# Finer release of the gathered-row buffer in the edge-aggregation loop: hand-over between the tensor engine, the gather issuer and the set-up memsets

A Trainium2 kernel in raw Bass, reviewed for correctness before it was run.

## The reference

~~~python
import numpy as np
import jax
import jax.numpy as jnp
def _softmax(x, axis=-1):
    return jax.nn.softmax(x, axis=axis)
def _gelu(x):
    return jax.nn.gelu(x, approximate=True)
def _silu(x):
    return jax.nn.silu(x)
def _sigmoid(x):
    return jax.nn.sigmoid(x)
def _layernorm(x, axis=-1, eps=1e-05):
    m = jnp.mean(x, axis=axis, keepdims=True)
    v = jnp.var(x, axis=axis, keepdims=True)
    return (x - m) / jnp.sqrt(v + eps)
def _scatter_add(tgt, idx, src, axis=0):
    return tgt.at[idx].add(src)
def _segment_sum(src, seg, n):
    return jax.ops.segment_sum(src, seg, n)
kernel_name = 'mk_gps_d1_gnn_r8_ab289f'
def setup_inputs(seed: int=0):
    np.random.seed(seed)
    _w = jnp.asarray
    def _rec_inputs():
        import jax
        import jax.numpy as jnp
        _gk = jax.random.key(seed)
        x = -0.0002117 + 1 * jax.random.normal(jax.random.fold_in(_gk, 1), (6250, 256), jnp.float32)
        src = jax.random.randint(jax.random.fold_in(_gk, 2), (100000,), 0, 6250, jnp.int32)
        dst = jnp.minimum((6250 * jax.random.uniform(jax.random.fold_in(_gk, 3), (100000,)) ** 2.0).astype(jnp.int32), 49999)
        _o = jnp.argsort(dst, stable=True)
        src = src[_o]
        dst = dst[_o]
        return (x, src, dst)
    x, src, dst = _rec_inputs()
    def _L0_gnn_setup():
        import jax, jax.numpy as jnp
        import numpy as np
        N_NODES = 12500
        N_EDGES = 400000
        D_IN = 256
        D_OUT = 256
        LEAKY_SLOPE = 0.01
        key = jax.random.key(seed)
        ks = jax.random.split(key, 8)
        s_in = 1.0 / np.sqrt(D_IN)
        s_out = 1.0 / np.sqrt(D_OUT)
        return {'features': jax.random.normal(ks[0], (N_NODES, D_IN), dtype=jnp.float32), 'indices': jax.random.randint(ks[1], (2, N_EDGES), 0, N_NODES, dtype=jnp.int64), 'W_layer': jax.random.uniform(ks[2], (D_OUT, D_IN), jnp.float32, -s_in, s_in), 'b_layer': jax.random.uniform(ks[3], (D_OUT,), jnp.float32, -s_in, s_in), 'w_a1': jax.random.uniform(ks[4], (1, D_OUT), jnp.float32, -s_out, s_out), 'b_a1': jax.random.uniform(ks[5], (1,), jnp.float32, -s_out, s_out), 'w_a2': jax.random.uniform(ks[6], (1, D_OUT), jnp.float32, -s_out, s_out), 'b_a2': jax.random.uniform(ks[7], (1,), jnp.float32, -s_out, s_out)}
    _L0_gnn_all = _L0_gnn_setup()
    _L0_gnn_in = {k: v for k, v in _L0_gnn_all.items() if k in ('W_layer', 'b_layer', 'w_a1', 'b_a1', 'w_a2', 'b_a2')}
    del _L0_gnn_all
    def _L0_mix_setup():
        import jax, jax.numpy as jnp
        import numpy as np
        D_MODEL = 256
        NUM_HEADS = 8
        DEPTH = D_MODEL // NUM_HEADS
        B, L = (32, 512)
        def _feature_map(x):
            return jax.nn.elu(x) + 1.0
        key = jax.random.key(seed)
        ks = jax.random.split(key, 9)
        sc = 1.0 / np.sqrt(D_MODEL)
        return {'x': jax.random.normal(ks[0], (B, L, D_MODEL), dtype=jnp.float32), 'wq': jax.random.normal(ks[1], (D_MODEL, D_MODEL), dtype=jnp.float32) * sc, 'bq': jnp.zeros((D_MODEL,), dtype=jnp.float32), 'wk': jax.random.normal(ks[2], (D_MODEL, D_MODEL), dtype=jnp.float32) * sc, 'bk': jnp.zeros((D_MODEL,), dtype=jnp.float32), 'wv': jax.random.normal(ks[3], (D_MODEL, D_MODEL), dtype=jnp.float32) * sc, 'bv': jnp.zeros((D_MODEL,), dtype=jnp.float32), 'wo': jax.random.normal(ks[4], (D_MODEL, D_MODEL), dtype=jnp.float32) * sc, 'bo': jnp.zeros((D_MODEL,), dtype=jnp.float32)}
    _L0_mix_all = _L0_mix_setup()
    _L0_mix_in = {k: v for k, v in _L0_mix_all.items() if k in ('wq', 'bq', 'wk', 'bk', 'wv', 'bv', 'wo', 'bo')}
    del _L0_mix_all
    def _L0_ffn_setup():
        import jax, jax.numpy as jnp
        import numpy as np
        DIM = 256
        H = 8
        D = 64
        G = 64
        INNER = H * D
        SCALE = D ** (-0.5)
        key = jax.random.key(seed)
        ks = jax.random.split(key, 12)
        B, N = (4, 2048)
        x = jax.random.normal(ks[0], (B, N, DIM), dtype=jnp.float32)
        s = lambda fan_in: 1.0 / np.sqrt(fan_in)
        W_fx = jax.random.normal(ks[1], (DIM, INNER), dtype=jnp.float32) * s(DIM)
        b_fx = jnp.zeros((INNER,), dtype=jnp.float32)
        W_x = jax.random.normal(ks[2], (DIM, INNER), dtype=jnp.float32) * s(DIM)
        b_x = jnp.zeros((INNER,), dtype=jnp.float32)
        A = jax.random.normal(ks[3], (G, D), dtype=jnp.float32)
        Q, _ = jnp.linalg.qr(A.T)
        W_slice = Q[:, :G].astype(jnp.float32)
        b_slice = jnp.zeros((G,), dtype=jnp.float32)
        W_q = jax.random.normal(ks[4], (D, D), dtype=jnp.float32) * s(D)
        W_k = jax.random.normal(ks[5], (D, D), dtype=jnp.float32) * s(D)
        W_v = jax.random.normal(ks[6], (D, D), dtype=jnp.float32) * s(D)
        W_out = jax.random.normal(ks[7], (INNER, DIM), dtype=jnp.float32) * s(INNER)
        b_out = jnp.zeros((DIM,), dtype=jnp.float32)
        temperature = jnp.ones((1, H, 1, 1), dtype=jnp.float32) * 0.5
        return {'x': x, 'W_fx': W_fx, 'b_fx': b_fx, 'W_x': W_x, 'b_x': b_x, 'W_slice': W_slice, 'b_slice': b_slice, 'W_q': W_q, 'W_k': W_k, 'W_v': W_v, 'W_out': W_out, 'b_out': b_out, 'temperature': temperature}
    _L0_ffn_all = _L0_ffn_setup()
    _L0_ffn_in = {k: v for k, v in _L0_ffn_all.items() if k in ('W_fx', 'b_fx', 'W_x', 'b_x', 'W_slice', 'b_slice', 'W_q', 'W_k', 'W_v', 'W_out', 'b_out', 'temperature')}
    del _L0_ffn_all
    return {'x': x, 'src': src, 'dst': dst, 'L0_gnn_W_layer': _L0_gnn_in['W_layer'], 'L0_gnn_b_layer': _L0_gnn_in['b_layer'], 'L0_gnn_w_a1': _L0_gnn_in['w_a1'], 'L0_gnn_b_a1': _L0_gnn_in['b_a1'], 'L0_gnn_w_a2': _L0_gnn_in['w_a2'], 'L0_gnn_b_a2': _L0_gnn_in['b_a2'], 'L0_mix_wq': _L0_mix_in['wq'], 'L0_mix_bq': _L0_mix_in['bq'], 'L0_mix_wk': _L0_mix_in['wk'], 'L0_mix_bk': _L0_mix_in['bk'], 'L0_mix_wv': _L0_mix_in['wv'], 'L0_mix_bv': _L0_mix_in['bv'], 'L0_mix_wo': _L0_mix_in['wo'], 'L0_mix_bo': _L0_mix_in['bo'], 'L0_ffn_W_fx': _L0_ffn_in['W_fx'], 'L0_ffn_b_fx': _L0_ffn_in['b_fx'], 'L0_ffn_W_x': _L0_ffn_in['W_x'], 'L0_ffn_b_x': _L0_ffn_in['b_x'], 'L0_ffn_W_slice': _L0_ffn_in['W_slice'], 'L0_ffn_b_slice': _L0_ffn_in['b_slice'], 'L0_ffn_W_q': _L0_ffn_in['W_q'], 'L0_ffn_W_k': _L0_ffn_in['W_k'], 'L0_ffn_W_v': _L0_ffn_in['W_v'], 'L0_ffn_W_out': _L0_ffn_in['W_out'], 'L0_ffn_b_out': _L0_ffn_in['b_out'], 'L0_ffn_temperature': _L0_ffn_in['temperature']}
def reference(x, src, dst, L0_gnn_W_layer, L0_gnn_b_layer, L0_gnn_w_a1, L0_gnn_b_a1, L0_gnn_w_a2, L0_gnn_b_a2, L0_mix_wq, L0_mix_bq, L0_mix_wk, L0_mix_bk, L0_mix_wv, L0_mix_bv, L0_mix_wo, L0_mix_bo, L0_ffn_W_fx, L0_ffn_b_fx, L0_ffn_W_x, L0_ffn_b_x, L0_ffn_W_slice, L0_ffn_b_slice, L0_ffn_W_q, L0_ffn_W_k, L0_ffn_W_v, L0_ffn_W_out, L0_ffn_b_out, L0_ffn_temperature):
    import jax
    import jax.numpy as jnp
    def _L0_gnn_ref(features, indices, W_layer, b_layer, w_a1, b_a1, w_a2, b_a2):
        import jax, jax.numpy as jnp
        import numpy as np
        N_NODES = 12500
        N_EDGES = 400000
        D_IN = 256
        D_OUT = 256
        LEAKY_SLOPE = 0.01
        n = features.shape[0]
        h = features @ W_layer.T + b_layer
        a1 = (h @ w_a1.T + b_a1)[:, 0]
        a2 = (h @ w_a2.T + b_a2)[:, 0]
        row = indices[0]
        col = indices[1]
        v = jax.nn.leaky_relu(a1[row] + a2[col], negative_slope=LEAKY_SLOPE)
        m = jax.ops.segment_max(v, row, num_segments=n)
        ev = jnp.exp(v - m[row])
        s = jax.ops.segment_sum(ev, row, num_segments=n)
        att = ev / s[row]
        out = jax.ops.segment_sum(att[:, None] * h[col], row, num_segments=n)
        return out
    def _L0_mix_ref(x, wq, bq, wk, bk, wv, bv, wo, bo):
        import jax, jax.numpy as jnp
        import numpy as np
        D_MODEL = 256
        NUM_HEADS = 8
        DEPTH = D_MODEL // NUM_HEADS
        B, L = (32, 512)
        def _feature_map(x):
            return jax.nn.elu(x) + 1.0
        b, l, _ = x.shape
        q = (x @ wq + bq).reshape(b, l, NUM_HEADS, DEPTH)
        k = (x @ wk + bk).reshape(b, l, NUM_HEADS, DEPTH)
        v = (x @ wv + bv).reshape(b, l, NUM_HEADS, DEPTH)
        q = _feature_map(q)
        k = _feature_map(k)
        kv = jnp.einsum('blhd,blhe->bhde', k, v)
        k_sum = jnp.sum(k, axis=1)
        qkv = jnp.einsum('blhd,bhde->blhe', q, kv)
        normalizer = jnp.einsum('blhd,bhd->blh', q, k_sum) + 1e-06
        out = qkv / normalizer[..., None]
        out = out.reshape(b, l, D_MODEL)
        return out @ wo + bo
    def _L0_ffn_ref(x, W_fx, b_fx, W_x, b_x, W_slice, b_slice, W_q, W_k, W_v, W_out, b_out, temperature):
        import jax, jax.numpy as jnp
        import numpy as np
        DIM = 256
        H = 8
        D = 64
        G = 64
        INNER = H * D
        SCALE = D ** (-0.5)
        B, N, _ = x.shape
        fx_mid = (x @ W_fx + b_fx).reshape(B, N, H, D).transpose(0, 2, 1, 3)
        x_mid = (x @ W_x + b_x).reshape(B, N, H, D).transpose(0, 2, 1, 3)
        temp = jnp.clip(temperature, 0.1, 5.0)
        slice_weights = jax.nn.softmax((x_mid @ W_slice + b_slice) / temp, axis=-1)
        slice_norm = slice_weights.sum(axis=2)
        slice_token = jnp.einsum('bhnc,bhng->bhgc', fx_mid, slice_weights)
        slice_token = slice_token / (slice_norm[..., None] + 1e-05)
        q = slice_token @ W_q
        k = slice_token @ W_k
        v = slice_token @ W_v
        attn = jax.nn.softmax(jnp.einsum('bhgc,bhkc->bhgk', q, k) * SCALE, axis=-1)
        out_slice = jnp.einsum('bhgk,bhkc->bhgc', attn, v)
        out_x = jnp.einsum('bhgc,bhng->bhnc', out_slice, slice_weights)
        out_x = out_x.transpose(0, 2, 1, 3).reshape(B, N, INNER)
        return out_x @ W_out + b_out
    edge_index = jnp.stack([src, dst])
    xn = _layernorm(x, axis=-1)
    x = x + _L0_gnn_ref(xn, edge_index, L0_gnn_W_layer, L0_gnn_b_layer, L0_gnn_w_a1, L0_gnn_b_a1, L0_gnn_w_a2, L0_gnn_b_a2) + _L0_mix_ref(xn[None], L0_mix_wq, L0_mix_bq, L0_mix_wk, L0_mix_bk, L0_mix_wv, L0_mix_bv, L0_mix_wo, L0_mix_bo)[0]
    x = x + _L0_ffn_ref(_layernorm(x, axis=-1)[None], L0_ffn_W_fx, L0_ffn_b_fx, L0_ffn_W_x, L0_ffn_b_x, L0_ffn_W_slice, L0_ffn_b_slice, L0_ffn_W_q, L0_ffn_W_k, L0_ffn_W_v, L0_ffn_W_out, L0_ffn_b_out, L0_ffn_temperature)[0]
    return x
_drawn_inputs = setup_inputs
def setup_inputs(seed=0):
    import zlib
    import numpy as np
    out = dict(_drawn_inputs(seed))
    spreads = {'L0_mix_bq': (0.0, 2.0),
     'L0_mix_bk': (0.0, 2.0),
     'L0_mix_bv': (0.0, 0.1),
     'L0_mix_bo': (0.0, 0.1),
     'L0_ffn_b_fx': (0.0, 0.1),
     'L0_ffn_b_x': (0.0, 0.8),
     'L0_ffn_b_slice': (0.0, 2.0),
     'L0_ffn_b_out': (0.0, 0.1),
     'L0_ffn_temperature': (0.5, 0.6)}
    factors = {'L0_gnn_w_a1': 3.868,
     'L0_mix_wq': 8.0,
     'L0_mix_wk': 5.018,
     'L0_mix_wv': 3.007,
     'L0_ffn_W_x': 8.0,
     'L0_ffn_W_slice': 8.0,
     'L0_ffn_W_q': 8.0,
     'L0_ffn_W_k': 8.0}
    for name, (base, spread) in spreads.items():
        noise = np.random.default_rng([zlib.crc32(name.encode()), seed]).standard_normal(out[name].shape)
        drawn = base * np.exp(spread * noise) if base else spread * noise
        out[name] = jnp.asarray(drawn.astype(out[name].dtype))
    for name, factor in factors.items():
        out[name] = (out[name] * factor).astype(out[name].dtype)
    return out
~~~

## The kernel before

This version passed the check below.

Parts that the change does not touch are left out, as marked.

~~~python
from contextlib import ExitStack
import concourse.bass as bass
from concourse import mybir
F32 = mybir.dt.float32
I32 = mybir.dt.int32
BF16 = mybir.dt.bfloat16
F16 = mybir.dt.float16
ALU = mybir.AluOpType
ACT = mybir.ActivationFunctionType
AX = mybir.AxisListType.X
N = 6250
D = 256
E = 100000
R = 125
RP = 126
T = N // R
DC = D // 128
JW = 784
JF = E // 128
BW = 56
NB = JW // BW
SB = 7
NS = JW // SB
SPB = BW // SB
HW = BW // 2
GPB = SPB // 2
GS = 8
GC = 1024 // 128
TW = D + 2
Q = 17
PQ = 2 * Q - 1
PAIR = PQ * 128 // GS
OWN_G, SHARED_G = (Q - 1) * 128 // GS, 128 // GS
REACH = OWN_G + SHARED_G
MOST_G = (E + NB * T * (GS - 1)) // GS
FULL = T // 2
ITEMS = 2 * (FULL + min(FULL, MOST_G // (REACH + 1)) + max(0, MOST_G - FULL * (REACH + 1)) // PAIR)
U = 3
LU = 2 * U
TAIL = T % LU or LU
ITEMS += (TAIL - ITEMS) % LU
DUMP = ITEMS // 2 * PAIR
OWN = 16384.0
SLOTS = 3
EMPTY_W, EMPTY_K = 671, 6
assert 128 * EMPTY_W * EMPTY_K == DUMP * 2 * GS
MIN_ROUNDS, MAX_ROUNDS = (T - TAIL) // LU, (ITEMS - TAIL) // LU
SURE = LU * (MIN_ROUNDS - 1)
assert BW * 128 // GS + T * (GS - 1) // GS + 1 <= 1024
assert DUMP + NB * 1024 < 65536
HEADS = 8
HD = D // HEADS
FH = 8
G = 64
INNER = FH * G
IC = INNER // 128
EPS = 1e-5
LN_EPS = 1e-5
NORM_EPS = 1e-6
SLICE_SCALE = G ** -0.5
# ... lines 61 to 78 left out
def bass_gps(nc, x, src, dst, gnn_W, gnn_b, gnn_wa1, gnn_ba1, gnn_wa2, gnn_ba2,
# ... lines 80 to 82 left out
    with ctx:
        def sem(name):
            return ctx.enter_context(nc.semaphore(name))
        def row(v):
            return v.rearrange("(a d) -> a d", a=1)
        psum = ctx.enter_context(nc.psum_tensor("psum", [128, 8 * 512], F32))
        bank = [psum[:, 512 * i:512 * (i + 1)] for i in range(8)]
        X = ctx.enter_context(nc.sbuf_tensor("X", [R, T, D], F32))
        BIG_W = T * INNER
        REST_W = 14800
        big = ctx.enter_context(nc.sbuf_tensor("big", [128, BIG_W], F32))
        rest = ctx.enter_context(nc.sbuf_tensor("rest", [128, REST_W], F32))
        table = nc.dram_tensor("node_table", [N, TW], F32, kind="Internal").ap()
        sw_store = nc.dram_tensor("slice_weights", [ITEMS + 2, 128, IC * RP], F32, kind="Internal").ap()
        xn_store = nc.dram_tensor("normalised_turned", [T, 128, DC * R], F32, kind="Internal").ap()
        groups = nc.dram_tensor("edge_groups", [DUMP + NB * 1024, 2 * GS], I32, kind="Internal").ap()
# ... lines 99 to 113 left out
        ROW_W = D + 3 + 2 * D
        BK_AT, BO_AT = D + 3, 2 * D + 3
        KEPT_AT = REST_W - DC * D - 2 * DC - (ROW_W + 1) // 2
        MIX_AT = KEPT_AT - DC * D - DC * HEADS - D
        mixing = Arena(rest, MIX_AT, KEPT_AT)
        M = mixing.take(128, DC, D)
# ... lines 120 to 124 left out
        with ExitStack() as _:
# ... lines 126 to 131 left out
            HALF_S = 64
# ... lines 133 to 207 left out
            WT = b.take(128, DC, D + 3)
            W_at = b.at
            ht = b.take(R, 2, TW + 1)
            W = Arena(big, W_at, b.at).take(128, DC, D)
# ... lines 212 to 215 left out
            TURNED_AT, STARTS_AT, ROW_STEPS, KSUM_AT = 256, 384, 10, 260
            UNITS = [[] for _ in range(NB)]
# ... lines 218 to 227 left out
            HOT_FREE = -(-b.at // (BW * T // 2))
            LATE = UNITS[9][0]
# ... lines 230 to 241 left out
            with nc.Block(no_gpsimd_drain=True) as block:
# ... lines 243 to 273 left out
                def _(pool):
# ... lines 275 to 361 left out
                    for u in range(SLOTS):
                        pool.wait_ge(scattered[u], 16 * GC * len(range(u, NB, SLOTS)))
                @block.tensor
                def _(pe):
# ... lines 366 to 591 left out
                def _(dve):
# ... lines 593 to 747 left out
                    def places_of_groups(k):
# ... lines 749 to 755 left out
                        dve.tensor_reduce(seg_sum, bank[1][:, at:at + 2 * GC].rearrange("p (c w) -> p c w", w=2), AX,
                                          ALU.add).then_inc(segs, 1)
                        dve.wait_ge(segs, min(3 * k + 5, 3 * NB))
                        dve.tensor_tensor(slot_buf[:, u], seg_sum, group_id, ALU.add).then_inc(slots_ready, 1)
                    def item_flags():
# ... lines 761 to 774 left out
                        dve.tensor_scalar(item_tile[:, 1:ITEMS + 1], item_row[0:1], float(T - 1), None,
                                          ALU.min).then_inc(flags, 1)
                        step(dve.tensor_copy(item_half, item_row))
                        step(dve.tensor_scalar(item_half, item_half, 1, None, ALU.bitwise_and))
# ... lines 779 to 781 left out
                        step(dve.scalar_tensor_tensor(shared_half, shared_half, 1024.0,
                                                      second_half.rearrange("p (b w) -> p w b", w=2)[:, 1], ALU.mult, ALU.add))
                        step(dve.tensor_scalar(in_use, iota_r[0:1, 0:MAX_ROUNDS], float(LU), float(TAIL), ALU.mult, ALU.add))
                        step(dve.tensor_scalar(in_use, in_use, begun[0:1, T - 1:T], None, ALU.is_lt))
                        step(dve.tensor_reduce(scal[:, 0:1], in_use, AX, ALU.add))
# ... lines 787 to 791 left out
                    def bias_rows():
                        m = [0]
                        def part(ins, wait=True):
                            m[0] += 1
                            ins.then_inc(row_done, 1)
# ... lines 797 to 802 left out
                        dve.tensor_scalar(bq1, bq, 1.0, None, ALU.add).then_inc(va_done, 1)
                        part(dve.tensor_tensor(brow[:, D + 1:D + 3], bank[7][0:65, 8:10], ba[0:65], ALU.add), False)
                        part(dve.memset(brow[:, D:D + 1], 1.0), False)
                        part(dve.memset(ones3, 1.0), False)
                        part(dve.memset(row3, 0.0))
                        part(dve.tensor_copy(row_part, brow), False)
                        part(dve.tensor_copy(row3[0:1], brow[0:1]))
                        part(dve.tensor_tensor(brow, brow, row_part, ALU.subtract))
                        part(dve.tensor_copy(row_part, brow), False)
                        part(dve.tensor_copy(row3[32:33], brow[32:33]))
                        part(dve.tensor_tensor(row3[64:65], brow[64:65], row_part[64:65], ALU.subtract))
                        assert m[0] == ROW_STEPS
                    def normalisers():
# ... lines 816 to 840 left out
                    for k in range(NB):
# ... lines 842 to 845 left out
                        spread(k, 0)
                        for i in range(2 if k + 1 < NB else 0):
                            choose(GPB * (k + 1) + i)
                        spread(k, 1)
                        for i in range(2, GPB if k + 1 < NB else 2):
                            choose(GPB * (k + 1) + i)
                    unpack(NB - 1)
# ... lines 853 to 856 left out
                    dve.wait_ge(a12_done, T)
                    dve.tensor_reduce(mins[0:R, 0:1], A12[:, :, 0], AX, ALU.min).then_inc(head_done, 1)
                    dve.wait_ge(ks_summed, T)
                    dve.tensor_reduce(ksum_col, bank[7][:, KSUM_AT:KSUM_AT + DC * T].rearrange("p (t c) -> p c t", c=DC), AX,
# ... lines 861 to 864 left out
                    dve.tensor_copy(kxT.rearrange("p c n -> p (c n)"), bank[0][:, :]).then_inc(head_done, 1)
                    dve.tensor_reduce(mins[0:1, 1:2], bank[5][0:1, 0:R], AX, ALU.min).then_inc(head_done, 1)
                    dve.wait_ge(mix_made, 5 + 128 // HD)
                    dve.wait_ge(head_psum, 3)
# ... lines 869 to 888 left out
        with ExitStack() as _:
            b = Arena(big, 0, BIG_W)
            Gt = b.take(128, U, Q * TW)
            P = b.take(128, U, Q, R)
            O = b.take(128, U, Q, RP, dtype=BF16)
            own_T = b.take(R, Q * 128, dtype=BF16)
            yT = b.take(128, DC, R)
            L = b.take(R, INNER)
# ... lines 897 to 904 left out
            WL = a.take(128, DC, INNER)
# ... lines 906 to 909 left out
            ident_one = a.take(R, RP)
            top, tot, inv = (a.take(R, FH) for _ in range(3))
            stat, mv = a.take(R, 6), a.take(R, 2)
            ve, log_ve, rs, corr, scale2, shift2 = (a.take(R, 1) for _ in range(6))
            V = a.take(128, R, Q)
            item = a.take(128, U, Q * 2, dtype=I32)
            score = a.take(128, U, Q)
            local = a.take(128, Q, 2, dtype=BF16)
            row_id_made = a.take(128, RP, dtype=BF16)
            most = a.take(128, R)
            Wsl, bx, bsl, temp = a.take(G, G), a.take(G, FH), a.take(128, G), a.take(128, FH)
            fw_in, fw_psum, fw_done, folded = sem("fw_in"), sem("fw_psum"), sem("fw_done"), sem("folded")
            tops = a.take(R, 2)
            zs, ls = a.take(R, 2), a.take(R, 2)
            mo, fade, keepf, left = (a.take(R, 1) for _ in range(4))
            base, base_left = a.take(R, T), a.take(R, T)
            base_parts = a.take(R, T, 3, dtype=BF16)
            parts = a.take(R, 3, 2, dtype=BF16)
            ident16 = a.take(128, 128, dtype=BF16)
            cm_e = a.take(128, Q, 2)
            z, weight = a.take(128, Q), a.take(128, Q)
            AGG = a.take(R, D + 1)
            sinv, sinv_last = a.take(R, 1), a.take(R, 1)
            GROUPS = [range(g, min(g + 4, Q)) for g in range(0, Q, 4)]
            PARTS = [range(8), range(8, Q)]
            FRESH = [Q, Q - 1]
            TURNS = [range(g, min(g + 8, Q)) for g in range(0, Q, 8)]
            NG = len(TURNS)
            assert NG == 3
            bT, bMost, bAgg, bSum, bF = (0, 1, 2), 3, 4, 5, 7
            bMix = bT[2]
            spare = Arena(big, U * Q * TW + (TAIL % U) * Q * R, U * Q * TW + (TAIL % U + 1) * Q * R)
            bF2, yT2, L2, swT2 = bT[0], spare.take(128, DC, R), spare.take(R, INNER), spare.take(128, IC, RP)
            row_id_words = bank[bMost][:, 256:256 + RP // 2]
            row_id = row_id_words.bitcast(BF16)
            xn_in = a.take(128, U, DC, R)
            q_exp, q_in = a.take(128, DC, R), a.take(128, DC, R)
            qn = a.take(128, DC, R)
            norm, norm_inv = a.take(R, HEADS), a.take(R, HEADS)
            normT = a.take(HEADS, R)
            NORM_AT, TURN_AT, MIXED_AT, Q_AT = 64, 128, 256, 260
            xn_here = [sem(f"xn_here{u}") for u in range(U)]
            q_psum, q_low, q_expd, q_made = (sem(n) for n in ("q_psum", "q_low", "q_expd", "q_made"))
            norm_psum, norm_eps, norm_rec, normT_psum, normT_done, inv_psum, qn_done, mix_psum, mixed = (sem(n) for n in (
                "norm_psum", "norm_eps", "norm_rec", "normT_psum", "normT_done", "inv_psum", "qn_done", "mix_psum", "mixed"))
            item_in, half_gathered, rest_gathered, half_used, used = ([sem(f"{n}{u}") for u in range(U)] for n in (
                "item_in", "half_gathered", "rest_gathered", "half_used", "used"))
            (s_set, s_score, s_rows, s_v, s_most, s_mostT, s_small, s_parts, s_fade, s_turned, s_cm, s_cme, s_z, s_exp, s_w,
             s_agg, s_x, s_fin, s_local, s_base) = (sem(n) for n in (
                 "set_up", "scored", "rows_marked", "v_built", "most_done", "most_turned", "small_step", "parts_done",
                 "fade_done", "own_turned", "cm_psum", "cm_copied", "z_step", "exp_done", "w_built", "agg_step", "x_added",
                 "final_step", "local_copied", "base_step"))
            v_turned, marked, s_temp = sem("v_turned"), sem("marked"), sem("temp_step")
            mark = a.take(1, 1)
            SM, SZ, SA, SL = 7, 4, 4, 7
# ... lines 965 to 968 left out
            with nc.Block() as block:
                @block.sync
                def _(sp):
                    more = sp.value_load(rounds, min_val=MIN_ROUNDS, max_val=MAX_ROUNDS)
                    view = groups[0:DUMP].rearrange("(b g) w -> b (g w)", g=PAIR)
                    def load(i, pair, odd, u):
                        sp.wait_ge(s_score, 3 * i)
                        at = REACH * 2 * GS if odd else 0
                        own = view[bass.ds(pair, 1), at:at + OWN_G * 2 * GS].rearrange("b (p f) -> (b p) f", p=128)
                        sp.dma_start(item[:, u, 0:2 * (Q - 1)], own).then_inc(item_in[u], 16)
# ... lines 979 to 992 left out
                        sp.dma_start(bsl, row(b_slice).to_broadcast([128, G])).then_inc(fw_in, 16)
                        sp.dma_start(temp, temperature.rearrange("a h b c -> (a b c) h").to_broadcast([128, FH])
                                     ).then_inc(fw_in, 16)
                    attention_weights = ((Wfx, W_fx.rearrange("(c p) n -> p c n", p=128)), (bfx, b_fx.rearrange("(h c) -> h c", h=FH)), (Wq, W_q),
                                         (Wk, W_k), (Wv, W_v), (Wo, W_out.rearrange("(h c) d -> c h d", h=FH)),
                                         (bout, row(b_out).to_broadcast([R, D])))
                    for to, of in attention_weights:
                        sp.dma_start(to, of).then_inc(aw_in, 16)
                    for i in range(SURE):
                        if i:
                            load(i, i // 2, i % 2, i % U)
                        load_xn(i + 1, (i + 1) % U)
                    with sp.Fori(MIN_ROUNDS - 1, more) as k:
                        for j in range(LU):
                            load(LU * k + j, U * k + j // 2, j % 2, j % U)
                            load_xn(LU * k + j + 1, (j + 1) % U)
                    for j in range(TAIL):
                        load(LU * more + j, U * more + j // 2, j % 2, j % U)
                        load_xn(LU * more + j + 1, (j + 1) % U)
                @block.gpsimd
                def _(pool):
                    more = pool.value_load(rounds, min_val=MIN_ROUNDS, max_val=MAX_ROUNDS)
                    def gather(k, j):
                        u, n, odd = j % U, 2 * k + j // U, j % 2
                        for part, (freed, gathered) in enumerate(((half_used, half_gathered), (used, rest_gathered))):
                            pool.wait_ge(freed[u], n + 1)
                            pool.wait_ge(marked, 2 * (LU * k + j) + part)
                            if part == 0:
                                pool.wait_ge(item_in[u], 32 * (n + 1))
                            pool.tensor_tensor(mark, iota_r[0:1, 0:1], iota_r[0:1, 0:1], ALU.add).then_inc(marked, 1)
                            for q in range(PARTS[part][0], min(PARTS[part][-1] + 1, FRESH[odd])):
                                pool.indirect_dma_start(
                                    Gt[:, u, q * TW:(q + 1) * TW], None, table,
                                    bass.IndirectOffsetOnAxis(ap=item[:, u, 2 * q:2 * q + 1], axis=0)
                                ).then_inc(gathered[u], 16)
                    for i in range(SURE):
                        gather(i // LU, i % LU)
                    with pool.Fori(MIN_ROUNDS - 1, more) as k:
                        for j in range(LU):
                            gather(k, j)
                    for j in range(TAIL):
                        gather(more, j)
                @block.tensor
                def _(pe):
                    more = pe.value_load(rounds, min_val=MIN_ROUNDS, max_val=MAX_ROUNDS)
                    pe.wait_ge(fw_in, 80)
                    for h in range(FH):
                        for c in range(DC):
                            i = h * DC + c
                            mm = pe.transpose(bank[i // 4][0:G, (i % 4) * 128:(i % 4 + 1) * 128],
                                              Wx[:, c, h * G:(h + 1) * G], ident)
                    mm.then_inc(fw_psum, 1)
                    pe.wait_ge(fw_done, 9)
                    for c in range(DC):
                        for h in range(FH):
# ... lines 1048 to 1053 left out
                    pe.wait_ge(aw_in, 112)
                    for i, w in enumerate((Wq, Wk, Wv)):
                        mm = pe.transpose(bank[7][0:G, i * G:(i + 1) * G], w, ident[0:G, 0:G])
                    mm.then_inc(fw_psum, 1)
# ... lines 1058 to 1071 left out
                    pe.matmul(bank[bAgg][0:R, 0:D + 1], zero_row[:, 0:R], zero_row[:, 0:D + 1], start=True,
                              stop=True).then_inc(used[U - 1], 1)
                    bank16 = [bank[i][0:R].bitcast(BF16) for i in bT]
                    pe.wait_ge(s_set, 3)
                    def turn(i, u):
                        pe.wait_ge(s_rows, i + 1)
                        for g, qs in enumerate(TURNS):
                            pe.wait_ge(s_turned, NG * i + g + 1)
                            for j, q in enumerate(qs):
                                mm = pe.transpose(bank16[g][:, j * 128:(j + 1) * 128], O[:, u, q, 0:R], ident16)
                            mm.then_inc(v_turned, 1)
                    def turn_largest(i):
                        pe.wait_ge(s_most, i + 1)
                        pe.transpose(bank[bMost][0:R, 0:128], most, ident).then_inc(s_mostT, 1)
                    def spread(i):
                        pe.wait_ge(s_turned, NG * i + 2 * NG)
                        pe.wait_ge(s_parts, 4 * i + 4)
                        pe.wait_ge(s_cme, i)
                        for q in range(Q):
                            mm = pe.matmul(bank[bMost][:, 128 + 6 * q:128 + 6 * q + 6], own_T[:, q * 128:(q + 1) * 128],
                                           parts.rearrange("p s w -> p (s w)"), start=True, stop=True)
                        mm.then_inc(s_cm, 1)
                    def sum_edges(i, u, odd, of):
                        for qs in of:
                            pe.wait_ge(s_w, Q * i + (qs[-1] + 1))
                            for q in qs:
                                at = u if q < FRESH[odd] else (u - 1) % U
                                mm = pe.matmul(bank[bAgg][0:R, 0:D + 1], P[:, u, q, :],
                                               Gt[:, at, q * TW:q * TW + D + 1], start=q == 0, stop=q == Q - 1)
                            if qs[-1] == PARTS[0][-1]:
                                mm.then_inc(half_used[u], 1)
                            if qs[-1] == Q - 1:
                                mm.then_inc(used[u], 1)
                    def turn_y(n, u, to=bF, freed=0):
                        pe.wait_ge(y_done, n + 1)
                        pe.wait_ge(swT_done, n - freed)
                        for c in range(DC):
                            mm = pe.transpose(bank[to][:, c * R:(c + 1) * R], y[:, u, c * 128:(c + 1) * 128],
                                              ident[0:R, 0:R])
                        mm.then_inc(yT_psum, 1)
                    def logits(n, to=bF, yT=yT):
                        pe.wait_ge(yT_done, n + 1)
                        pe.matmul(bank[to][0:R, :], ones3[:, 0:R], bias3, start=True, stop=False)
                        for c in range(DC):
                            mm = pe.matmul(bank[to][0:R, :], yT[:, c, :], WL[:, c, :], start=False, stop=c == DC - 1)
                        mm.then_inc(l_psum, 1)
                    def turn_weights(n, to=bF, L=L):
                        pe.wait_ge(sw_done, n + 1)
                        for c in range(IC):
                            mm = pe.matmul(bank[to][:, c * RP:(c + 1) * RP], L[:, c * 128:(c + 1) * 128], ident_one,
                                           start=True, stop=True)
                        mm.then_inc(swT_psum, 1)
                    def tokens(n, u, L=L, last=False):
                        for c in range(DC):
# ... lines 1126 to 1160 left out
                    def step(i, j, k, ahead, final=False):
                        u, n, odd = j % U, 2 * k + j // U, j % 2
                        v, w, nv = (u + 1) % U, (u + 2) % U, n + 1 if u == U - 1 else n
                        spread(i)
                        logits(i)
                        norms(i + 1)
                        if ahead:
                            turn(i + 1, v)
                        sum_edges(i, u, odd, GROUPS[:3])
                        turn_inverse(i + 1)
                        turn_weights(i)
                        sum_edges(i, u, odd, GROUPS[3:])
                        spread_inverse(i + 1)
                        if ahead:
# ... lines 1175 to 1192 left out
                    for i in range(SURE):
                        step(i, i % LU, i // LU, True)
                    with pe.Fori(MIN_ROUNDS - 1, more) as k:
                        for j in range(LU):
                            step(LU * k + j, j, k, True)
                    for j in range(TAIL):
                        step(LU * more + j, j, more, j < TAIL - 1, j == TAIL - 1)
                    last = LU * more + TAIL
                    turn_y(last + 1, (TAIL + 1) % U, bF, 1)
                    logits(last + 1)
# ... lines 1203 to 1208 left out
                def _(act):
                    act.preload_act_table_set("natural_log_exp_and_others")
                    more = act.value_load(rounds, min_val=MIN_ROUNDS, max_val=MAX_ROUNDS)
                    def turned(i):
                        act.wait_ge(s_cm, i)
                        for g, qs in enumerate(TURNS):
                            w = 128 * len(qs)
                            act.wait_ge(v_turned, NG * i + (g + 1))
                            act.copy(own_T[:, g * 1024:g * 1024 + w], bank[bT[g]][0:R].bitcast(BF16)[:, 0:w]
                                     ).then_inc(s_turned, 1)
                    def scores(i, u, part):
                        if part == 0:
                            act.wait_ge(s_most, i)
                        act.wait_ge(s_score, 3 * (i + U - 1) + 1 + 2 * part)
                        for q in PARTS[part]:
                            act.activation(V[:, :, q], O[:, u, q, 0:R], ACT.Copy, scale=score[:, u, q:q + 1]).then_inc(s_v, 1)
                    def turned_y(n, of=bF, yT=yT, freed=0):
                        act.wait_ge(yT_psum, n + 1)
                        act.wait_ge(l_psum, n - freed)
                        act.copy(yT.rearrange("p c r -> p (c r)"), bank[of][:, 0:DC * R]).then_inc(yT_done, 1)
                    def soft_exp(n, L=L):
# ... lines 1230 to 1234 left out
                    def turned_inverse(m):
                        act.wait_ge(normT_psum, m)
                        act.copy(normT, bank[bMix][0:HEADS, TURN_AT:TURN_AT + R]).then_inc(normT_done, 1)
                    def keep_weights(n, of=bF, swT=swT, freed=0):
                        act.wait_ge(swT_psum, n + 1)
                        act.wait_ge(sw_out, 16 * (n - freed))
                        act.wait_ge(norm_done, n - freed)
                        act.copy(swT.rearrange("p c r -> p (c r)"), bank[of][:, 0:IC * RP]).then_inc(swT_done, 1)
                        act.wait_ge(swT_done, n + 1)
# ... lines 1244 to 1285 left out
                    turned(0)
                    for part in range(2):
                        scores(0, 0, part)
                    for i in range(SURE):
                        step(i, i % U, True)
                    with act.Fori(MIN_ROUNDS - 1, more) as k:
                        for j in range(LU):
                            step(LU * k + j, j % U, True)
                    for j in range(TAIL):
                        step(LU * more + j, j % U, j < TAIL - 1, j == TAIL - 1)
                    last = LU * more + TAIL
                    turned_y(last, bF2, yT2, 1)
                    root(last)
                    soft_exp(last, L2)
                    normalise(last, (TAIL + 1) % U)
                    turned_y(last + 1)
                    keep_weights(last, bF2, swT2)
                    soft_exp(last + 1)
                    keep_weights(last + 1, freed=1)
                @block.vector
                def _(dve):
                    more = dve.value_load(rounds, min_val=MIN_ROUNDS, max_val=MAX_ROUNDS)
                    dve.memset(keepf, 0.0).then_inc(used[0], 1)
                    dve.memset(sinv, 0.0).then_inc(used[1], 1)
                    dve.memset(tops, 0.0).then_inc(half_used[0], 1)
                    dve.memset(zs, 0.0).then_inc(half_used[1], 1)
                    dve.memset(most, 0.0).then_inc(s_score, 3 * (U - 1))
                    dve.memset(top, 0.0).then_inc(half_used[2], 1)
                    dve.memset(norm_inv, 0.0).then_inc(q_psum, U)
                    dve.memset(zero_row, 0.0).then_inc(fw_done, 1)
                    dve.memset(slice_norm, 0.0).then_inc(s_set, 1)
                    dve.memset(cm_e, 0.0).then_inc(s_set, 1)
                    dve.memset(norm, 0.0).then_inc(qn_done, U)
                    dve.memset(y[:, 0], 0.0).then_inc(y_done, 1)
                    dve.memset(bias3, 0.0).then_inc(fw_done, 1)
                    dve.memset(ones3, 1.0).then_inc(fw_done, 1)
                    dve.memset(ident_one[:, R:RP], 1.0).then_inc(fw_done, 1)
                    dve.tensor_copy(ident_one[:, 0:R], ident[0:R, 0:R]).then_inc(fw_done, 1)
                    dve.memset(AGG, 0.0).then_inc(s_fin, 1)
                    dve.tensor_copy(ident16, ident).then_inc(s_set, 1)
                    dve.memset(left, 0.0).then_inc(s_turned, NG)
                    dve.tensor_copy(row_id_made, iota_r[:, 1:RP + 1]).then_inc(s_fin, 1)
                    dve.tensor_scalar(base, A12[:, :, 1], a2min[0:R], None, ALU.add).then_inc(s_base, 1)
                    dve.wait_ge(s_base, 1)
                    dve.tensor_copy(base_parts[:, :, 0], base).then_inc(s_base, 1)
                    dve.wait_ge(s_base, 2)
                    dve.tensor_tensor(base_left, base, base_parts[:, :, 0], ALU.subtract).then_inc(s_base, 1)
                    dve.wait_ge(s_base, 3)
                    dve.tensor_copy(base_parts[:, :, 1], base_left).then_inc(s_base, 1)
                    dve.wait_ge(s_base, 4)
                    dve.tensor_tensor(base_parts[:, :, 2], base_left, base_parts[:, :, 1], ALU.subtract).then_inc(s_base, 1)
                    dve.wait_ge(s_base, 5)
                    dve.wait_ge(s_fin, 2)
                    dve.wait_ge(fw_in, 80)
                    dve.tensor_scalar(temp, temp, 0.1, 5.0, ALU.max, ALU.min).then_inc(s_temp, 1)
                    dve.wait_ge(s_temp, 1)
                    dve.reciprocal(temp, temp).then_inc(s_temp, 1)
# ... lines 1343 to 1394 left out
                    def query_below(m):
                        dve.wait_ge(q_psum, U + m)
                        dve.wait_ge(q_made, DC * (m - 1))
                        for c in range(DC):
                            dve.tensor_scalar(q_exp[:, c, :], bank[bAgg][:, Q_AT + c * R:Q_AT + (c + 1) * R], bq[:, c:c + 1],
                                              0.0, ALU.add, ALU.min).then_inc(q_low, 1)
                    def query_feature(m):
                        dve.wait_ge(q_expd, m)
# ... lines 1403 to 1417 left out
                    def add_x(i, tile, final=False):
# ... lines 1419 to 1423 left out
                        if final:
                            dve.tensor_scalar(left, sinv_last, 1.0, None, ALU.mult).then_inc(s_agg, 1)
                        else:
                            soft_total(i)
                        dve.bn_stats(stat, X[:, tile, :]).then_inc(ln_step, 1)
                        dve.wait_ge(ln_step, SL * i + 1)
                        if final:
                            dve.tensor_scalar(keepf, sinv_last, 1.0, None, ALU.mult).then_inc(s_agg, 1)
                        else:
                            soft_inverse(i)
                        dve.bn_aggr(mv, stat).then_inc(ln_step, 1)
# ... lines 1435 to 1442 left out
                    def finish_norm(i):
# ... lines 1444 to 1451 left out
                        dve.scalar_tensor_tensor(shift2, mv[:, 0:1], -1.0, scale2, ALU.mult, ALU.mult).then_inc(ln_step, 1)
                    def soft_below(n, of=bF, L=L, freed=0):
                        dve.wait_ge(l_psum, n + 1)
                        dve.tensor_reduce(top, split(bank[of][0:R, :]), AX, ALU.max).then_inc(l_top, 1)
                        dve.wait_ge(l_top, n + 1)
                        dve.wait_ge(sum_psum, n - freed)
                        dve.tensor_tensor(split(L), split(bank[of][0:R, :]), top.unsqueeze(2).to_broadcast([R, FH, G]),
                                          ALU.subtract).then_inc(l_sub, 1)
                    def soft_total(n, L=L):
# ... lines 1461 to 1474 left out
                    def mark_rows(i, j, k):
                        u, n, odd = j % U, 2 * k + j // U, j % 2
                        codes = item[:, u, :].rearrange("p (q w) -> p q w", w=2)[:, :, 1:2]
                        dve.wait_ge(item_in[u], 32 * (n + 1))
                        dve.wait_ge(s_rows, i)
                        if odd:
                            dve.tensor_scalar(local[:, Q - 1:Q], codes[:, Q - 1:Q].to_broadcast([128, 1, 2]),
                                              shared_half[:, bass.ds(U * k + j // 2, 1)], None, ALU.subtract).then_inc(s_base, 1)
                        dve.tensor_scalar(local[:, 0:FRESH[odd]], codes[:, 0:FRESH[odd]].to_broadcast([128, FRESH[odd], 2]),
                                          second_half[:, bass.ds(i, 1)], None, ALU.subtract).then_inc(s_local, 1)
                        if odd:
                            dve.wait_ge(s_base, 7 + U * k + j // 2)
                        dve.wait_ge(s_local, i + 1)
                        dve.tensor_tensor(O[:, u].rearrange("p q (a b) -> p q a b", b=2),
# ... lines 1489 to 1491 left out
                                          ALU.is_equal).then_inc(s_rows, 1)
                    def scores(j, k, part):
                        u, m, odd = j % U, j // U, j % 2
                        rows, before = (Gt[:, w, :].rearrange("p (q w) -> p q w", q=Q) for w in (u, (u - 1) % U))
                        gathered = (half_gathered, rest_gathered)[part]
                        lo, hi = PARTS[part][0], min(PARTS[part][-1] + 1, FRESH[odd])
                        per_round = sum(min(PARTS[part][-1] + 1, FRESH[w]) - lo for w in range(2))
                        landed = sum(min(PARTS[part][-1] + 1, FRESH[(u + w) % 2]) - lo for w in range(m + 1))
                        dve.wait_ge(gathered[u], 16 * per_round * k + 16 * landed)
                        if part and odd:
                            dve.tensor_scalar(score[:, u, hi:Q], before[:, hi:Q, D + 1], a2min, None,
                                              ALU.subtract).then_inc(s_score, 1)
                        dve.tensor_scalar(score[:, u, lo:hi], rows[:, lo:hi, D + 1], a2min, None,
                                          ALU.subtract).then_inc(s_score, 2 if part and not odd else 1)
                    def largest(i):
                        dve.wait_ge(s_v, Q * i + Q)
# ... lines 1508 to 1531 left out
                    def exponents(i, u):
# ... lines 1533 to 1541 left out
                        dve.wait_ge(s_z, SZ * i + 3)
                        dve.tensor_scalar(z, z, 0.0, None, ALU.min).then_inc(s_z, 1)
                    def weigh(i, u):
                        dve.wait_ge(s_exp, i + 1)
# ... lines 1546 to 1611 left out
        SW_GROUP = 10
        SW = big[:, 0:T * IC * RP].rearrange("p (t c r) -> p t c r", t=T, c=IC)
        sw_in = [sem(f"sw_in{i}") for i in range(T // SW_GROUP)]
        bSum = 5
        with ExitStack() as _:
# ... lines 1617 to 1620 left out
            Z = a.take(G, FH, D)
# ... lines 1622 to 1625 left out
            OB = 5
# ... lines 1627 to 1630 left out
            with nc.Block() as block:
# ... lines 1632 to 1641 left out
                def _(pe):
# ... lines 1643 to 1681 left out
                    for h in range(FH):
                        lo, i = (h % 2) * G, h // 2
                        if h % 2 == 0:
                            pe.wait_ge(ae, (5 + i if i < 2 else 8))
                        mm = pe.matmul(bank[2 + i][lo:lo + G, 0:D], PT[:, head(h)], Z[:, h, :], start=True, stop=True)
                        if h % 2:
# ... lines 1688 to 1700 left out
                def _(act):
# ... lines 1702 to 1708 left out
                    for i in range(IC):
                        act.wait_ge(ap, (6 + i if i < 2 else 7 + i))
                        act.copy(Z[:, 2 * i:2 * i + 2, :].rearrange("k h d -> k (h d)"), bank[4 + i][0:G, :]).then_inc(ae, 1)
                    act.wait_ge(ad, 12)
# ... lines 1713 to 1765 left out
_INS = ["x", "src", "dst", "L0_gnn_W_layer", "L0_gnn_b_layer", "L0_gnn_w_a1", "L0_gnn_b_a1", "L0_gnn_w_a2",
# ... lines 1767 to 1769 left out
def kernel(**inputs):
# ... lines 1771 to 1776 left out
    for name in _INS:
        a = _np.ascontiguousarray(inputs[name])
        arrays[f"in_{name}_dram"] = a
        args.append(nc.dram_tensor(f"in_{name}_dram", a.shape, _mybir.dt.from_np(a.dtype), kind="ExternalInput").ap())
    result = nc.dram_tensor("out_dram", (N, D), F32, kind="ExternalOutput").ap()
# ... lines 1782 to 1785 left out
~~~

## The change

Each gathered slot of `Gt` holds 17 row blocks, and until now the first eight were given back to the gather queue together. The change gives blocks 0–3 and 4–7 back separately, so the gathers for the item three steps later can start as soon as the first four matmuls of the current item are done. `half_used` now counts two steps per item, and the gather loop walks three `FREED` parts. The score readers keep their two `PARTS` and their old landed counts.

~~~diff
--- before.py
+++ after.py
@@ -931,8 +931,9 @@
             AGG = a.take(R, D + 1)
             sinv, sinv_last = a.take(R, 1), a.take(R, 1)
             GROUPS = [range(g, min(g + 4, Q)) for g in range(0, Q, 4)]
             PARTS = [range(8), range(8, Q)]
+            FREED = [range(4), range(4, 8), range(8, Q)]
             FRESH = [Q, Q - 1]
             TURNS = [range(g, min(g + 8, Q)) for g in range(0, Q, 8)]
             NG = len(TURNS)
             assert NG == 3
@@ -1013,15 +1014,16 @@
                 def _(pool):
                     more = pool.value_load(rounds, min_val=MIN_ROUNDS, max_val=MAX_ROUNDS)
                     def gather(k, j):
                         u, n, odd = j % U, 2 * k + j // U, j % 2
-                        for part, (freed, gathered) in enumerate(((half_used, half_gathered), (used, rest_gathered))):
-                            pool.wait_ge(freed[u], n + 1)
-                            pool.wait_ge(marked, 2 * (LU * k + j) + part)
+                        for part, (freed, gathered) in enumerate(((half_used, half_gathered), (half_used, half_gathered),
+                                                                  (used, rest_gathered))):
+                            pool.wait_ge(freed[u], n + 1 if part == 2 else 2 * n + part + 1)
+                            pool.wait_ge(marked, len(FREED) * (LU * k + j) + part)
                             if part == 0:
                                 pool.wait_ge(item_in[u], 32 * (n + 1))
                             pool.tensor_tensor(mark, iota_r[0:1, 0:1], iota_r[0:1, 0:1], ALU.add).then_inc(marked, 1)
-                            for q in range(PARTS[part][0], min(PARTS[part][-1] + 1, FRESH[odd])):
+                            for q in range(FREED[part][0], min(FREED[part][-1] + 1, FRESH[odd])):
                                 pool.indirect_dma_start(
                                     Gt[:, u, q * TW:(q + 1) * TW], None, table,
                                     bass.IndirectOffsetOnAxis(ap=item[:, u, 2 * q:2 * q + 1], axis=0)
                                 ).then_inc(gathered[u], 16)
@@ -1097,9 +1099,9 @@
                             for q in qs:
                                 at = u if q < FRESH[odd] else (u - 1) % U
                                 mm = pe.matmul(bank[bAgg][0:R, 0:D + 1], P[:, u, q, :],
                                                Gt[:, at, q * TW:q * TW + D + 1], start=q == 0, stop=q == Q - 1)
-                            if qs[-1] == PARTS[0][-1]:
+                            if qs[-1] in (FREED[0][-1], FREED[1][-1]):
                                 mm.then_inc(half_used[u], 1)
                             if qs[-1] == Q - 1:
                                 mm.then_inc(used[u], 1)
                     def turn_y(n, u, to=bF, freed=0):
@@ -1306,12 +1308,12 @@
                 def _(dve):
                     more = dve.value_load(rounds, min_val=MIN_ROUNDS, max_val=MAX_ROUNDS)
                     dve.memset(keepf, 0.0).then_inc(used[0], 1)
                     dve.memset(sinv, 0.0).then_inc(used[1], 1)
-                    dve.memset(tops, 0.0).then_inc(half_used[0], 1)
-                    dve.memset(zs, 0.0).then_inc(half_used[1], 1)
+                    dve.memset(tops, 0.0).then_inc(half_used[0], 2)
+                    dve.memset(zs, 0.0).then_inc(half_used[1], 2)
                     dve.memset(most, 0.0).then_inc(s_score, 3 * (U - 1))
-                    dve.memset(top, 0.0).then_inc(half_used[2], 1)
+                    dve.memset(top, 0.0).then_inc(half_used[2], 2)
                     dve.memset(norm_inv, 0.0).then_inc(q_psum, U)
                     dve.memset(zero_row, 0.0).then_inc(fw_done, 1)
                     dve.memset(slice_norm, 0.0).then_inc(s_set, 1)
                     dve.memset(cm_e, 0.0).then_inc(s_set, 1)
~~~

## The check

The check is the build for the chip, then a run in the instruction-level simulator with its race detector on. The run must end, and the outputs must be finite and agree with the reference within bounds. The ways it can end:

A. it passes
B. a data race: two accesses to the same memory (SBUF, PSUM or DRAM) that nothing orders, a PSUM bank conflict among them
C. a semaphore race: a wait that different increments can meet, or an increment or clear that is not ordered with a wait and can change what the wait sees
D. deadlock or hang: instructions wait on each other for ever, whether the build finds the cycle, the simulator stops, or the run times out
E. NaN or inf turns up in an output or on the way
F. wrong values: finite, but they differ from the reference by more than the check allows
G. a read of memory that was never written or still holds another tile's data, or an access out of bounds
H. the build refuses the kernel: no space, an operand or instruction that the hardware rules do not allow, or a check of the builder such as low-precision accumulation
I. the chip stops the program with an error

## The review, before the run

**Release of `Gt` blocks (highest risk).** PE reads `Gt[:, at, q * TW:q * TW + D + 1]` and the Pool queue overwrites the same block for the item three later. `GROUPS` for Q = 17 ends at q = 3, 7, 11, 15, 16. `qs[-1] in (FREED[0][-1], FREED[1][-1])` therefore fires at 3 and 7, exactly twice per item, because the step covers `GROUPS[:3]` and `GROUPS[3:]` once each.

The increment rides on the last matmul of the group, and PE finishes matmuls in order. Part 0 rewrites only q = 0..3 and part 1 only q = 4..7. A gather of block 0 beside a matmul still reading block 4 touches disjoint columns.

**Counts on `half_used[u]`.** The memsets add 2. Slot use n then waits for `2 * n + part + 1`.
- For n = 0 the waits are 1 and 2, both met by the memset.
- For n = 1 they are 3 and 4, met by the q = 3 and q = 7 groups of use 0.
- In general, use n−1 brings the count to 2n+1 and then 2n+2.

An increment of 2 meeting a wait of 1 is no novelty: `s_score` starts at 6 and SP waits for 3. PE's first increment depends on gathers that waited on the memset, so the two sources are ordered.

**`used[u]`.** It still steps once per item, and part 2 waits for `n + 1` as before. Initial increments are unchanged.

**The other reader of a released block.** DVE `scores` reads column D+1 of each block. The q = 3 group waits for `s_w` at `Q * i + 4`. Weights come after `s_exp`, after the maxima, and after both score parts through `s_score` and `s_v`. Waiting at 4 instead of 8 keeps that chain, since all 17 weights follow the whole-item exponent.

**The block borrowed by odd items.** Odd items read q = 16 of slot u−1. The next item in that slot is odd and stops at `FRESH[1]` = 16, so that block is not rewritten until six items after it was gathered. It belongs to part 2, whose gate did not change.

**`half_gathered[u]`.** Parts 0 and 1 both increment it, four transfers each, which gives 8 × 16 = 128 per item as before. DVE waits for `16 * per_round * k + 16 * landed` with `PARTS[0] = range(8)`, so it needs all eight. The next use's first transfer cannot fill this wait early. It follows the q = 3 group, which follows the DVE wait itself.

**Reuse of `P`.** A weakened part 0 gate could matter if DVE relied on it before rewriting `P[:, u]`. The score waits also need the part 1 transfers (gated by q = 7) and the part 2 transfers (gated by `used`). The ordering DVE inherits is the old one.

**`marked`.** There are three marks per item, and the wait is `len(FREED) * (LU * k + j) + part`. Part 1 waits for 3i+1 and the next item's part 0 for 3i+3. Each rewrite of `mark` follows the previous one. The count tops out at 3 × 122 = 366.

**`item` offsets.** The load wait is at part 0 and the later parts follow in Pool order. SP reloads only after `s_score` shows the earlier item's gathers landed.

**Deadlock.** Part 0's gate is weaker than before. Part 1's is what the first half had, and part 2's is unchanged. Pool's order over q is the same, so no new cycle appears.

**Loop boundaries.** The `SURE` = 42 unrolled items, the `Fori` body of 6 and the tail of 2 all use the same formula with k and j. The register expressions 4k+c and 18k+c are of the same kind as the old 2k+c and 12k+c.

**Build and numerics.** No allocation, shape, dtype or accumulation order changes. Every q from 0 to `FRESH[odd]` − 1 is gathered once.

**Least trusted place.** The omitted lines could hold another wait on `half_used` or `marked` written for the old counts, which would now be met too early. The visible chains need none: `P` is protected through the gather semaphores.

Chances: A 93%, B 2.5%, C 1.5%, D 1%, E 0.3%, F 0.7%, G 0.4%, H 0.4%, I 0.2%.

Forecast: A.

## The result

The version passed the check. It also gave the right result on a Trainium2 chip.

## Which parts matter

Each of these was run through the same check:

- the change without its part at lines 1017 to 1019 (from `for part, (freed, gathered) in enumerate(((half_used, half_gathered), `) of the kernel before: deadlocked ("DeadlockException: Deadlock detected! / simulate(): machine quiescent with 21 timeline(s) still parked — deadlock: /   core 0 I-12925: parked on SemWait { wait: SyncWait { sync_type: semaphore, id: 200, ant_name: Some("scored"), wait_mode: sem_ge_imm, wait_value: Some(7), wait_reg: None }, receive_overhead_ns: 8 }")
- the change without its part at lines 1310 to 1313 (from `dve.memset(tops, 0.0).then_inc(half_used[0], 1)`) of the kernel before: deadlocked ("DeadlockException: Deadlock detected! / simulate(): machine quiescent with 20 timeline(s) still parked — deadlock: /   core 0 I-14384: parked on SemWait { wait: SyncWait { sync_type: semaphore, id: 200, ant_name: Some("scored"), wait_mode: sem_ge_imm, wait_value: Some(7), wait_reg: None }, receive_overhead_ns: 8 }")

## Why

The change alters who counts what on one hand-over. Three places must agree: the Pool waits, the PE increments and the starting values. The full version passed. With the Pool lines left out, and separately with the memset lines left out, the run deadlocked.

**Count on `half_used[u]`.** The memsets `.then_inc(half_used[0], 2)` and its two siblings start each slot at 2. PE adds one when `qs[-1] in (FREED[0][-1], FREED[1][-1])`, that is after q = 3 and after q = 7. `GROUPS` ends at 3, 7, 11, 15 and 16, so this is two per item. Pool waits for `2 * n + part + 1`: 1 and 2 on the slot's first use, 3 and 4 on its second. The values 3 and 4 can only come from the q = 3 and q = 7 groups of the first use.

**Starting value, shown by a run.** With the memsets back at 1, Pool issues blocks 0–3 of item 0. It then stands before blocks 4–7, waiting for `half_used[0]` to reach 2. That increment belongs to PE's first group of item 0.

In code order PE's group comes after its wait on `s_w`, and the weights come after DVE's scores. The scores wait for 8 × 16 = 128 on `half_gathered[0]`, and only 4 × 16 = 64 are coming. The message shows a wait on "scored" for 7. In the printed code that value belongs to `scores(0, 0, 0)` on ACT: 3·(0 + 2) + 1, with the memset having left `s_score` at 6.

**Pool loop head, shown by a run.** With the old head and the new `range(FREED[part][0], ...)`, only two parts exist. Part 0 sends blocks 0–3 to `half_gathered`, and part 1 sends blocks 4–7 to `rest_gathered`. Blocks 8–16 are never gathered.

DVE's wait for 128 again sees 64 from item 0. Item 3's gather comes later in Pool's order and cannot fill the gap. It needs `item_in[0]` at 64, SP loads item 3 only after `s_score` reaches 9, and `s_score` stays at 6. The same wait for 7 is reported.

**Reuse of the gathered bytes.** Part 0 rewrites only q = 0..3, after the matmul that last read them. Part 1 does the same for q = 4..7. DVE's score reads of those blocks lie further up the same chain, through `s_score`, `s_v`, the exponent and `s_w`. Some of its links are in omitted lines; the race detector's pass covers them. The block q = 16 that an odd item borrows stays under `used`, which did not change.

**Count on `half_gathered[u]`.** Parts 0 and 1 together still give 128 per item, so DVE's `landed` arithmetic over `PARTS` holds. Item 3's transfers cannot fill item 0's wait: they need the q = 3 group, which follows that wait.

**`marked`.** There are three increments per item, and `len(FREED) * (LU * k + j) + part` matches them in the unrolled part, the `Fori` body and the tail.

**Slips not run.**
- Keeping the PE test at `PARTS[0][-1]` would add one per item. Item 3's part 1 would wait for 4 on slot 0 with 3 there, and by the counts it would hang.
- Waiting for `2 * n + 1` in both parts would release blocks 4–7 after the q = 3 group, while matmuls 4–7 may still read them.
- Keeping the factor 2 on `marked` would let a rewrite of `mark` start without waiting for the one before.

The runs do not test the PE increment, the `marked` factor or the `FREED` range on their own. The first run also reverts three lines at once. Whether the finer release saves time is not shown.

## On a chip

The simulator follows one modelled timing of the indirect DMAs, and a chip may land them in another order. By the code, DVE waits for the full sum of both parts before any later transfer can raise the same semaphore; the Trainium skill's page on DMA warns that, on a shared semaphore, a later transfer's early increments can fill an earlier wait. This version also gave the right result on a Trainium2 chip, but how often and under what load is not shown.

## The review in hindsight

The forecast was right. The deciding step was the count on `half_used[u]`: "For n = 0 the waits are 1 and 2, both met by the memset", followed by n = 1 being met by the q = 3 and q = 7 groups. The run with the memsets at 1 confirms it, since Pool then cannot pass the wait for 2.

The `half_gathered` paragraph was also right that DVE "needs all eight". By the counts in the code, both deadlocks are that wait left at 64 of 128; the messages themselves show the wait on "scored" that follows from it. The point that the next use cannot fill the wait early closed the race on the shared semaphore.

The review named omitted waits on `half_used` or `marked` as the least trusted place. The pass gives no sign of one.

## What to carry to other kernels

When a buffer's release is split into finer pieces, change the starting value, the increments per use and the wait formula together, and check the first two uses of one slot with numbers: here a starting value one too low stopped the first item. Check that the consumer's total still equals what the producer's new parts send to that same semaphore. If several transfers share a semaphore, show that the next use's first transfer can start only after the wait it might otherwise fill, or only after all the transfers which that wait counts have landed.
